# A change to a kernel

A Trainium2 kernel in raw Bass. Each change is traced through the code before it is run; then its result is given, and at the end why.

## The inputs

From the reference program:

~~~python
kernel_name = 'mk_adj_resnorm_d2_adj_r2_4769e9'
~~~

The reference program's inputs, by name, type and shape:

~~~text
x: float32 [32, 256, 128]
adj: int32 [32, 256, 256]
L0_gnn_W: float32 [128, 128]
L0_gnn_b: float32 [128]
L0_gnn_a: float32 [64, 1]
L1_gnn_W1: float32 [64, 128]
L1_gnn_b1: float32 [64]
L1_gnn_g1: float32 [64]
L1_gnn_be1: float32 [64]
L1_gnn_W2: float32 [1, 64]
L1_gnn_b2: float32 [1]
L1_gnn_Wg: float32 [128, 128]
L1_gnn_bg: float32 [128]
L1_gnn_gg: float32 [128]
L1_gnn_beg: float32 [128]
L1_gnn_Wt: float32 [128, 256]
L1_gnn_bt: float32 [128]
~~~

## The kernel

This version passes the check below. Parts that the changes do not touch are left out, as marked.

~~~python
from contextlib import ExitStack
import concourse.bass as bass
from concourse import mybir
ALU = mybir.AluOpType
ACT = mybir.ActivationFunctionType
AX = mybir.AxisListType
F32 = mybir.dt.float32
I32 = mybir.dt.int32
P = 128
EPS = 1e-5
MASKED = -float(2 ** 53)
ABS_BITS = 0x7FFFFFFF
def gnn_pair_kernel(nc, x, adj, W0, b0, a0, W1, b1, g1, be1, W2, b2, Wg, bg, gg, beg, Wt, bt, out):
    B, N, C = x.shape
    O = W1.shape[0]
    DH = a0.shape[0] // 2
    H = C // DH
    NT = N // P
    TILES = B * NT
    HALF = N // 2
    RING = N + HALF
    GI = 16
    CH = GI * HALF
    BANK = 512
    CHUNKS = N // GI
    PAIRS = CHUNKS // 2
    ND = 4
    HC = CH // 2
    NREC = B * PAIRS * 4
    SUMS, SQUARES = B * 192, B * 192 + B * PAIRS
    WIN = 2 * (PAIRS - 1)
    assert N == 2 * P and C == P and 2 * O == P and CHUNKS == 16 and HC == 2 * BANK
    scratch = nc.dram_tensor("ring_scores", (B, N * HALF), F32)
    kept = nc.dram_tensor("kept_h", (B, PAIRS, P, HC), F32)
    with ExitStack() as ctx:
# ... lines 36 to 39 left out
        def sem(name):
            return ctx.enter_context(nc.semaphore(name))
        rows = sb("rows", [P, TILES, C])
        ring = sb("ring", [P, B * RING])
        yt = sb("yt", [P, B * N])
        diff = sb("diff", [P, ND, CH])
        hcopy = sb("hcopy", [P, 4, HC])
        habs = sb("habs", [P, 4, HC])
        ident = sb("ident", [P, P])
        w1t = sb("w1t", [P, O])
        w0v = sb("w0v", [P, C + H])
        wgt = sb("wgt", [P, P])
        wtt = sb("wtt", [P, 2, P])
        par = sb("par", [P, 64])
# ... lines 54 to 56 left out
        adjt = sb("adjt", [P, 2, NT * N], I32)
# ... lines 58 to 62 left out
        btb = sb("btb", [P, C])
        small = sb("small", [P, 64])
        em = [ring[:, q * 2048:(q + 1) * 2048] for q in range(2)]
        ex = [ring[:, 4096 + q * 2048:4096 + (q + 1) * 2048] for q in range(2)]
        pt = ring[:, 8192:8192 + NT * H * N].rearrange("p (t h n) -> p t h n", t=NT, h=H)
# ... lines 68 to 75 stand in the diff
        ablk, b0col, b0b = diff[:, 2, 768:776], diff[:, 2, 776:777], diff[:, 2, 896:1024]
        biasrow = diff[:, 2, 1024:1024 + C + H]
        wraw = diff[:, 3, 0:512].rearrange("p (k n) -> p k n", k=4)
        l0s = [diff[:, 3, 512 + q * 64:576 + q * 64].rearrange("p (k t h) -> p k t h", k=8, t=NT) for q in range(2)]
        sring = sb("sring", [P, BANK])
        prob = sb("prob", [P, NT, N])
        probt = sb("probt", [P, NT, N])
        agg = sb("agg", [P, NT, C])
        aggt = sb("aggt", [P, N])
        keptb = diff[:, 2:4, :].rearrange("p a (b n) -> p (a b) n", b=2)
        ys = [diff[:, q, 0:512] for q in range(2)]
        yz = [diff[:, q, 512:1024] for q in range(2)]
        xs = [diff[:, q, 1024:1536] for q in range(2)]
        onorm = [diff[:, 2 + q, 0:512] for q in range(2)]
        ps = [pb(f"ps{i}", [P, 2 * BANK]) for i in range(4)]
        ejp = ps[0][:, :].rearrange("p (h n) -> p h n", h=H)
        xtp = ps[1][:, 0:256]
        hp = ps[1][:, 0:NT * (C + H)].rearrange("p (t n) -> p t n", t=NT)
# ... lines 94 to 101 stand in the diff
        agp = ps[3][:, BANK:BANK + 256]
        yp = ps[3][:, BANK + 256:2 * BANK]
        w_loaded = sem("w_loaded")
        ident_zero = sem("ident_zero")
        ident_done = sem("ident_done")
# ... lines 107 to 119 left out
        mask_ready = sem("mask_ready")
        xit_ready = sem("xit_ready")
        xit_copied = sem("xit_copied")
        ej_ready = sem("ej_ready")
# ... lines 124 to 126 left out
        em_ready = sem("em_ready")
        mj_ready = sem("mj_ready")
        l0_small = sem("l0_small")
        bias_ready = sem("bias_ready")
        exp_done = sem("exp_done")
        pmax_done = sem("pmax_done")
        pt_ready = sem("pt_ready")
        pt_copied = sem("pt_copied")
# ... lines 135 to 140 stand in the diff
        ln_small = sem("ln_small")
        ln_var = sem("ln_var")
        ln_sqrt = sem("ln_sqrt")
        ln_ready = sem("ln_ready")
        ln_row = sem("ln_row")
# ... lines 146 to 150 left out
        h_ready = sem("h_ready")
        even_done = sem("even_done")
        st_sum = sem("st_sum")
        odd_done = sem("odd_done")
# ... lines 155 to 167 left out
        b_h = sem("b_h")
        b_copy = sem("b_copy")
        b_kept = sem("b_kept")
        sr_ready = sem("sr_ready")
# ... lines 172 to 210 left out
        def pair_windows(b, j):
            k, tp = j // 2, j % 2
            base = b * RING + 2 * HALF // 2 * tp + 8 * k
            step = HALF // 2
            xj = ring_ap(base + 1, [[step, 2], [1, 8], [1, HALF]])
            xi_ = ring_ap(base, [[step, 2], [1, 8], [0, HALF]])
            return xj, xi_
        def chunk4(buf):
# ... lines 219 to 221 left out
        def _(sp):
            rows_in = x.rearrange("b n c -> (b n) c").rearrange("(t p) c -> p t c", p=P)
            def load_l0(b, q):
                if not isinstance(b, int) or b >= 2:
                    sp.wait_ge(xit_ready, b - 1)
                    sp.wait_ge(em_ready, 2 * b - 2)
# ... lines 228 to 235 left out
            with sp.Fori(2, B - 1, 2) as b:
                load_l0(b, 0)
                load_l0(b + 1, 1)
            def keep(b, k):
                sp.wait_ge(kept_copied, b * PAIRS + k + 1)
                sp.dma_start(kept[b, k, :, :], hcopy[:, k % 4, :]).then_inc(kept_stored[k % 4], 16)
            with sp.Fori(0, B) as b:
                for k in range(PAIRS):
                    keep(b, k)
            for q in range(4):
                sp.wait_ge(kept_stored[q], 16 * B * PAIRS // 4)
            sp.wait_ge(params_ready, 1)
            def load_kept(b, k, free):
                if not free:
                    sp.wait_ge(sr_ready, b * PAIRS + k - 3)
# ... lines 251 to 256 left out
            def store_scores(b):
                sp.wait_ge(sr_copied, b + 1)
                for t in range(4):
                    sp.dma_start(scratch[b, t * (N // 4) * HALF:(t + 1) * (N // 4) * HALF].rearrange("(p n) -> p n", p=16),
                                 sring[32 * t:32 * t + 16, :]).then_inc(sr_stored, 16)
            def load_blocks(b, first):
# ... lines 263 to 267 left out
                base = b * (N * HALF)
                for n, (off, width) in enumerate([(0, P - 1), (P - 1, P), (P * (HALF - 1) + N - 1, P),
                                                  (P * (HALF - 1) + P - 1, P)]):
                    dst = ub[:, n, P - width:P]
                    sp.dma_start(dst, bass.AP(scratch, base + off, [[HALF - 1, P], [1, width]])).then_inc(u_loaded, 16)
            def graph(b, lead=False, first=False):
                for k in range(PAIRS):
                    load_kept(b, k, lead and k < 4)
                    if not lead:
                        if k == 3:
                            load_adj2(b - 1, first)
                        if k == 4:
                            store_scores(b - 1)
                        if k == 6:
                            load_blocks(b - 1, first)
            graph(0, lead=True)
            graph(1, first=True)
            with sp.Fori(2, B) as b:
                graph(b)
# ... lines 287 to 293 left out
            with sp.Fori(0, TILES // 4 - 1, 2) as g:
# ... lines 295 to 299 left out
        def _(pool):
            nc.gpsimd.memset(ident[:, :], 0.0).then_inc(ident_zero, 1)
            pool.wait_ge(ident_zero, 1)
            nc.gpsimd.affine_select(out=ident[:, :], in_=ident[:, :], compare_op=ALU.not_equal, fill=1.0, base=0,
                                    pattern=[[-1, P]], channel_multiplier=1).then_inc(ident_done, 1)
            nc.gpsimd.memset(band[:, :, :], 1.0).then_inc(band_one, 1)
            pool.wait_ge(band_one, 1)
            for n, (base, cm, step) in enumerate([(-1, -1, 1), (0, 1, -1), (-1, 1, -1), (-1, -1, 1)]):
                last = nc.gpsimd.affine_select(out=band[:, n, :], in_=band[:, n, :], compare_op=ALU.is_ge, fill=0.0,
# ... lines 309 to 314 stand in the diff
            with pool.Fori(0, TILES // 4 - 1, 2) as g:
                keep_rows(g, 0)
                keep_rows(g + 1, 1)
            def mask_blocks(b):
                pool.wait_ge(u_loaded, 64 * (b + 1))
                nc.gpsimd.tensor_tensor(ub[:, :, :], ub[:, :, :], band[:, :, :], ALU.mult).then_inc(u_masked, 1)
            with pool.Fori(0, B) as b:
                mask_blocks(b)
            def x_part(g, q):
                if not isinstance(g, int) or g >= 2:
                    pool.wait_ge(o_ready, g - 1)
                nc.gpsimd.tensor_copy(xs[q].rearrange("p (b n) -> p b n", b=2),
                                      ring_ap(g * 2 * RING, [[RING, 2], [1, N]])).then_inc(xs_ready, 1)
            pool.wait_ge(y_copied, B)
            pool.wait_ge(b_h, B * PAIRS)
            x_part(0, 0)
            x_part(1, 1)
            with pool.Fori(2, TILES // 4 - 1, 2) as g:
# ... lines 333 to 335 left out
        def _(act):
            act.dma_start(w0raw, W0).then_inc(w_loaded, 16)
            act.dma_start(wraw[0:O, 0, :], W1).then_inc(w_loaded, 16)
# ... lines 339 to 341 left out
            for h in range(H):
                act.dma_start(ablk[DH * h:DH * (h + 1), h:h + 1], a0[0:DH, :]).then_inc(a_loaded, 16)
                act.dma_start(ablk[DH * h:DH * (h + 1), H + h:H + h + 1], a0[DH:2 * DH, :]).then_inc(a_loaded, 16)
# ... lines 345 to 347 left out
            for col, v in enumerate([b1, g1, be1]):
                for half in range(2):
                    act.dma_start(par[half * O:(half + 1) * O, col:col + 1],
                                  v.rearrange("(n a) -> n a", a=1)).then_inc(par_loaded, 16)
            for half in range(2):
                act.dma_start(par[half * O:(half + 1) * O, 3:4], W2.rearrange("a n -> n a")).then_inc(par_loaded, 16)
            act.dma_start(par[:, 4:5], b2.rearrange("(a n) -> a n", a=1).to_broadcast([P, 1])).then_inc(par_loaded, 16)
            for col, v in ((5, bg), (6, gg), (7, beg)):
                act.dma_start(par[:, col:col + 1], v.rearrange("(n a) -> n a", a=1)).then_inc(par_loaded, 16)
            def transposed_x(b, q):
                act.wait_ge(xit_ready, b + 1)
                nc.scalar.activation(xit[q], xtp, ACT.Copy).then_inc(xit_copied, 1)
            def exps(b, q, first=False):
# ... lines 361 to 363 left out
                for t in range(NT):
                    for h in range(H):
                        c = slice(t * 1024 + h * N, t * 1024 + (h + 1) * N)
                        nc.scalar.activation(ex[q][:, c], em[q][:, c], ACT.Exp, bias=l0s[q][:, 4, t, h:h + 1])
                        last = nc.scalar.activation(em[q][:, c], em[q][:, c], ACT.Exp, scale=0.2,
                                                    bias=l0s[q][:, 5, t, h:h + 1])
                    last.then_inc(exp_done, 1)
            def copy_weights(b, first=False):
                for t in range(NT):
                    act.wait_ge(pt_ready, 2 * b + t + 1)
                    if not first:
                        act.wait_ge(out_ready, b)
# ... lines 376 to 398 stand in the diff
                act.wait_ge(ln_tr, g + 1)
                src = ps[q][:, 0:BANK].rearrange("p (b n) -> p b n", b=2)
                nc.scalar.activation(ring_ap(g * 2 * RING, [[RING, 2], [1, N]]), src, ACT.Copy)
                nc.scalar.activation(ring_ap(g * 2 * RING + N, [[RING, 2], [1, HALF]]), src[:, :, 0:HALF],
                                     ACT.Copy).then_inc(ln_copied, 1)
            with act.Fori(0, TILES // 4 - 1, 2) as g:
                to_ring(g, 0)
                to_ring(g + 1, 1)
            def absolute(n, j):
                act.wait_ge(sub_done, n + 1)
                nc.scalar.activation(diff[:, j % ND, :], diff[:, j % ND, :], ACT.Abs).then_inc(abs_done, 1)
            def odd_sums(b, k, first=False):
                act.wait_ge(h_ready, b * CHUNKS + 2 * k + 2)
                if not (first and k < 4):
# ... lines 413 to 421 stand in the diff
                    for j in (2 * k + 2, 2 * k + 3):
                        absolute(b * CHUNKS + j, j)
                    odd_sums(b, k, first)
            absolute(0, 0)
            absolute(1, 1)
            graph_sums(0, first=True)
            with act.Fori(1, B) as b:
                graph_sums(b)
            act.wait_ge(even_done, B * PAIRS)
            means = bass.AP(yt, 1, [[B * N, P], [3, NREC]])
            m2 = bass.AP(yt, 2, [[B * N, P], [3, NREC]])
            junk = habs[:, 0, 0:NREC]
            act.wait_ge(odd_done, B * PAIRS)
            nc.scalar.activation(junk, m2, ACT.Copy, accum_out=par[:, 16:17]).then_inc(st_act, 1)
            act.wait_ge(st_small, 2)
            act.wait_ge(st_act, 1)
            nc.scalar.activation(junk, means, ACT.Square, bias=par[:, 18:19], accum_out=par[:, 19:20]).then_inc(st_act, 1)
            act.wait_ge(st_small, 14)
            nc.scalar.activation(par[:, 36:37], par[:, 35:36], ACT.Sqrt).then_inc(st_act, 1)
            act.wait_ge(st_small, 18)
            nc.scalar.activation(par[:, 41:42], par[:, 39:40], ACT.Abs).then_inc(st_act, 1)
            act.wait_ge(params_ready, 1)
            for q in range(4):
                act.wait_ge(kept_stored[q], 16 * B * PAIRS // 4)
            def evacuate(b, k, lead=False):
                n = b * PAIRS + k
                act.wait_ge(b_h, n + 1)
                if not (lead and k < 2):
                    act.wait_ge(sr_ready, n - 1)
# ... lines 451 to 456 stand in the diff
            def take_scores(b, first):
                act.wait_ge(sr_ready, PAIRS * (b + 1))
                if not first:
                    act.wait_ge(sr_stored, 64 * b)
                nc.scalar.activation(sring[:, :], srp, ACT.Copy).then_inc(sr_copied, 1)
            def exponentials(b):
                act.wait_ge(sc_max, b + 1)
                for t in range(NT):
                    last = nc.scalar.activation(prob[:, t, :], prob[:, t, :], ACT.Exp, bias=small[:, 2 + t:3 + t],
                                                accum_out=small[:, 4 + t:5 + t])
                last.then_inc(prob_ready, 1)
            def probs_out(b):
                act.wait_ge(probt_ready, b + 1)
                nc.scalar.activation(probt[:, :, :], ppt.rearrange("p (t n) -> p t n", t=NT), ACT.Copy).then_inc(probt_copied, 1)
            def aggt_out(b):
                act.wait_ge(aggt_ready, b + 1)
                nc.scalar.activation(aggt[:, :], agp, ACT.Copy).then_inc(aggt_copied, 1)
            def y_out(b):
# ... lines 475 to 485 stand in the diff
                        if k == 7:
                            probs_out(b - 1)
                        if k == 2 and not first:
# ... lines 489 to 498 stand in the diff
            exponentials(B - 1)
            probs_out(B - 1)
            aggt_out(B - 1)
            y_out(B - 1)
# ... lines 503 to 505 left out
            def norm_y(g, q, first=False):
                if not first:
                    act.wait_ge(ys_ready, g - 1)
                nc.scalar.activation(yz[q], bass.AP(yt, g * BANK, [[B * N, P], [1, BANK]]), ACT.Identity,
                                     scale=small[:, 12:13], bias=small[:, 13:14]).then_inc(ys_z, 1)
            norm_y(0, 0, True)
            norm_y(1, 1, True)
            with act.Fori(2, TILES // 4 - 1, 2) as g:
# ... lines 514 to 518 left out
        def _(pe):
            pe.wait_ge(ident_done, 1)
            pe.wait_ge(w_loaded, 64)
            tw = ps[0]
            nc.tensor.transpose(tw[:, 0:P], w0raw, ident[:, :])
            nc.tensor.transpose(tw[:, P:P + O], wraw[0:O, 0, :], ident[0:O, 0:O])
            nc.tensor.transpose(tw[:, 2 * P:3 * P], wraw[:, 1, :], ident[:, :])
            nc.tensor.transpose(tw[:, 3 * P:4 * P], wraw[:, 2, :], ident[:, :])
            nc.tensor.transpose(tw[:, 4 * P:5 * P], wraw[:, 3, :], ident[:, :]).then_inc(wt_ready, 1)
            pe.wait_ge(w_copied, 1)
            pe.wait_ge(a_loaded, 16 * (2 * H + 1))
            nc.tensor.matmul(ps[1][:, 0:2 * H], w0tr, ablk, start=True, stop=True).then_inc(v_ready, 1)
            pe.wait_ge(cb_copied, 1)
            nc.tensor.matmul(ps[1][:, 512:512 + H], vjb[:, 0, :], ablk[:, 0:H], start=True, stop=False)
            nc.tensor.matmul(ps[1][:, 512:512 + H], vjb[:, 0, :], ablk[:, H:2 * H], start=False, stop=True).then_inc(cb_ready, 1)
            pe.wait_ge(v_copied, 1)
            def front(b, q, first=False):
                pe.wait_ge(xi_loaded[q], 8 * (b - q) + 16)
                if not first:
                    pe.wait_ge(ei_ready, b)
                for t in range(NT):
                    last = nc.tensor.transpose(xtp[:, t * P:(t + 1) * P], xi[q][:, t, :], ident[:, :])
                last.then_inc(xit_ready, 1)
                pe.wait_ge(xit_copied, b + 1)
                for t in range(NT):
                    last = nc.tensor.matmul(hp[:, t, :], xit[q][:, t * P:(t + 1) * P], w0v[:, :], start=True, stop=True)
                last.then_inc(hp_ready, 1)
                if not first:
                    pe.wait_ge(em_ready, 2 * b)
                for h in range(H):
                    last = nc.tensor.matmul(ejp[:, h, :], vjb[:, h, :], xit[q], start=True, stop=True)
                last.then_inc(ej_ready, 1)
            def transpose_weights(b, q, first=False):
                for t in range(NT):
                    pe.wait_ge(pmax_done, 2 * b + t + 1)
                    if not first:
                        pe.wait_ge(pt_copied, 2 * b + t - 1)
                    for jt in range(NT):
                        for h in range(H):
                            c = t * 1024 + h * N + jt * P
                            last = nc.tensor.transpose(ptp[t][:, jt * 512 + h * P:jt * 512 + (h + 1) * P],
                                                       ex[q][:, c:c + P], ident[:, :])
                    last.then_inc(pt_ready, 1)
            def weighted_sums(b, q, first=False):
# ... lines 563 to 566 left out
                else:
                    pe.wait_ge(row_ready, b)
                for dst, values in ((outp, True), (denp, False)):
                    for jt in range(NT):
                        for h in range(H):
                            w = hval[q][:, jt, h * DH:(h + 1) * DH] if values else ones
                            last = nc.tensor.matmul(dst[h * DH:(h + 1) * DH, :], w, pt[:, jt, h, :],
# ... lines 574 to 597 stand in the diff
            weighted_sums(B - 2, 0)
            sums_to_rows(B - 2)
            transpose_weights(B - 1, 1)
            weighted_sums(B - 1, 1)
            sums_to_rows(B - 1)
            def transpose_rows(g, q, first=False):
# ... lines 604 to 606 left out
                for t in range(4):
                    last = nc.tensor.transpose(ps[q][:, t * P:(t + 1) * P], onorm[q][:, t * P:(t + 1) * P], ident[:, :])
                last.then_inc(ln_tr, 1)
            transpose_rows(0, 0, True)
            transpose_rows(1, 1, True)
            with pe.Fori(2, TILES // 4 - 1, 2) as g:
# ... lines 613 to 630 stand in the diff
                for j in range(CHUNKS):
                    stat_chunk(b, j)
            for j in range(2):
                stat_chunk(B, j)
            pe.wait_ge(st_small, 3)
            nc.tensor.matmul(ps[2][:, 0:1], diag[:, :], par[:, 17:18], start=True, stop=True).then_inc(st_pe, 1)
            pe.wait_ge(st_small, 10)
            nc.tensor.matmul(ps[2][:, 512:514], diag[:, :], par[:, 28:30], start=True, stop=True).then_inc(st_pe, 1)
            pe.wait_ge(st_small, 21)
            nc.tensor.matmul(ps[2][:, 0:2], agg[0:O, 0, :], par[0:O, 42:44], start=True, stop=True).then_inc(st_pe, 1)
            pe.wait_ge(params_ready, 1)
            def score_products(k):
                for w in (wlin, wabs):
                    for t in range(4):
                        if w is wabs:
                            src = habs[:, 2 * (k % 2) + t // 2, :]
                        else:
                            src = keptb[:, k % 4, :] if t // 2 else hcopy[:, k % 2, :]
                        last = nc.tensor.matmul(srp[32 * t:32 * t + 32, :], w[:, WIN - 2 * k:WIN - 2 * k + 32],
                                                src[:, (t % 2) * BANK:(t % 2 + 1) * BANK],
                                                start=(k == 0 and w is wlin), stop=(k == PAIRS - 1 and w is wabs),
                                                skip_group_check=True)
                last.then_inc(sr_ready, 1)
            def pair(b, k, lead=False):
                n = b * PAIRS + k
# ... lines 656 to 662 stand in the diff
                    if k == 1 and not lead:
                        pe.wait_ge(sr_copied, b)
                    score_products((k - 1) % PAIRS)
            def scores(b):
                pe.wait_ge(u_masked, b + 1)
                nc.tensor.matmul(scp[:, 0:256], ident[:, :], ub[:, 0:2, :], start=True, stop=False, skip_group_check=True)
                nc.tensor.matmul(scp[:, 256:512], ident[:, :], ub[:, 2:4, :], start=False, stop=False, skip_group_check=True)
                for n, m in enumerate((0, 2, 1, 3)):
                    nc.tensor.matmul(scp[:, n * P:(n + 1) * P], ub[:, m, :], ident[:, :], start=False, stop=False,
                                     skip_group_check=True)
                for n in (0, 3):
                    last = nc.tensor.matmul(scp[:, n * P:(n + 1) * P], ident[:, :], diag[:, :], start=False, stop=(n == 3),
                                            skip_group_check=True)
                last.then_inc(sc_ready, 1)
            def transpose_probs(b):
                pe.wait_ge(prob_ready, b + 1)
                for t in range(NT):
                    for jt in range(NT):
                        last = nc.tensor.transpose(ppt[:, jt * N + t * P:jt * N + (t + 1) * P],
                                                   prob[:, t, jt * P:(jt + 1) * P], ident[:, :])
# ... lines 683 to 691 left out
            def transpose_agg(b):
                pe.wait_ge(agg_copied, b + 1)
                for t in range(NT):
                    last = nc.tensor.transpose(agp[:, t * P:(t + 1) * P], agg[:, t, :], ident[:, :])
# ... lines 696 to 699 left out
            def graph(b, lead=False, first=False):
                for k in range(PAIRS):
                    pair(b, k, lead)
                    if not lead:
                        if k == 5:
                            scores(b - 1)
                        if k == 7:
                            transpose_probs(b - 1)
                        if k == 0 and not first:
                            aggregate(b - 2)
                        if k == 2 and not first:
                            transpose_agg(b - 2)
                        if k == 3 and not first:
                            second_projection(b - 2)
            graph(0, lead=True)
            graph(1, first=True)
            with pe.Fori(2, B) as b:
                graph(b)
            pe.wait_ge(b_copy, B * PAIRS)
            pe.wait_ge(b_kept, B * PAIRS)
            score_products(PAIRS - 1)
# ... lines 721 to 728 left out
            def output(g, q, first=False):
# ... lines 730 to 733 left out
                for t in range(4):
                    nc.tensor.matmul(ps[q][:, t * C:(t + 1) * C], xs[q][:, t * P:(t + 1) * P], wtt[:, 0, :],
                                     start=True, stop=False)
                    last = nc.tensor.matmul(ps[q][:, t * C:(t + 1) * C], ys[q][:, t * P:(t + 1) * P], wtt[:, 1, :],
# ... lines 738 to 741 left out
            with pe.Fori(2, TILES // 4 - 1, 2) as g:
# ... lines 743 to 745 left out
        def _(dve):
# ... lines 747 to 751 left out
            dve.wait_ge(a_loaded, 16 * (2 * H + 1))
            v.tensor_copy(vjb[:, 0, :], bass.AP(b0col.tensor, b0col.offset, [list(b0col.ap[0]), [0, P]])).then_inc(cb_copied, 1)
            dve.wait_ge(wt_ready, 1)
            tw = ps[0]
            v.tensor_copy(w0tr, tw[:, 0:P]).then_inc(w_copied, 1)
            v.tensor_copy(w1t[:, :], tw[:, P:P + O])
# ... lines 758 to 763 left out
            v.tensor_copy(w0v[:, C:C + H], ps[1][:, 0:H])
            v.tensor_copy(vjb, bass.AP(ps[1], H, [[2 * BANK, P], [1, H], [0, P]]))
            v.tensor_copy(biasrow[:, C:C + H], ps[1][:, 512:512 + H])
            dve.wait_ge(b0b_loaded, 16)
            v.tensor_copy(biasrow[:, 0:C], b0b).then_inc(v_copied, 1)
            dve.wait_ge(v_copied, 1)
            def bcast(ap, dims):
                return bass.AP(ap.tensor, ap.offset, [list(ap.ap[0])] + dims)
            def front(b, q, first=False):
                k = l0s[q]
# ... lines 774 to 792 stand in the diff
                    c = slice(t * 1024, (t + 1) * 1024)
                    v.tensor_tensor(ex[q][:, c], ex[q][:, c], em[q][:, c], ALU.max).then_inc(pmax_done, 1)
            def maxima(b, q, first=False):
                k = l0s[q]
                for t in range(NT):
                    dve.wait_ge(em_ready, 2 * b + t + 1)
                    v.tensor_reduce(k[:, 1, t, :], em[q][:, t * 1024:(t + 1) * 1024].rearrange("p (h n) -> p h n", h=H),
# ... lines 800 to 802 left out
                v.tensor_tensor(k[:, 2], k[:, 0], k[:, 1], ALU.add).then_inc(l0_small, 1)
# ... lines 804 to 808 left out
                v.scalar_tensor_tensor(out=k[:, 7], in0=k[:, 2], scalar=0.2, in1=k[:, 3], op0=ALU.mult,
                                       op1=ALU.subtract).then_inc(l0_small, 1)
                dve.wait_ge(l0_small, 4 * b + 4)
                if not first:
                    dve.wait_ge(exp_done, 2 * b - 2)
# ... lines 814 to 828 stand in the diff
                    v.bn_stats(bass.AP(row_stat, (NT * b + t) * 6, [[TILES * 6, P], [1, 6]]),
                               bass.AP(rows, (NT * b + t) * C, [[TILES * C, P], [1, C]])).then_inc(row_stats, 1)
            front(0, 0, True)
            maxima(0, 0, True)
            front(1, 1, True)
            weights(0, 0)
            maxima(1, 1, True)
            dve.wait_ge(rows_loaded, 64)
# ... lines 837 to 852 stand in the diff
                me, mo = row_stat[:, :, 1], row_stat[:, :, 4]
                ve, vo = row_stat[:, :, 2], row_stat[:, :, 5]
                v.tensor_tensor(mu[:, :], me, mo, ALU.add).then_inc(done, 1)
                v.tensor_tensor(rstd[:, :], ve, vo, ALU.add).then_inc(done, 1)
                v.tensor_tensor(me, me, mo, ALU.subtract).then_inc(done, 1)
                dve.wait_ge(done, base + 3)
                v.tensor_tensor(me, me, me, ALU.mult).then_inc(done, 1)
                v.tensor_scalar(rstd[:, :], rstd[:, :], 1.0 / C, EPS, ALU.mult, ALU.add).then_inc(done, 1)
                v.tensor_scalar(mu[:, :], mu[:, :], 0.5, None, ALU.mult).then_inc(done, 1)
                dve.wait_ge(done, base + 6)
                v.scalar_tensor_tensor(out=rstd[:, :], in0=me, scalar=0.25, in1=rstd[:, :], op0=ALU.mult,
                                       op1=ALU.add).then_inc(ready, 1)
# ... lines 865 to 867 left out
            v.reciprocal(rstd[:, :], rstd[:, :]).then_inc(ln_ready, 1)
# ... lines 869 to 880 left out
            with dve.Fori(2, TILES // 4 - 1, 2) as g:
# ... lines 882 to 886 left out
            def subtract(b, j):
                xj, xi_ = pair_windows(b, j)
                v.tensor_tensor(chunk4(diff[:, j % ND, :]), xj, xi_, ALU.subtract).then_inc(sub_done, 1)
            def subtract_half(j):
                off = j * (B // 2) * RING
                v.tensor_tensor(diff[:, j % ND, :].rearrange("p (g i) -> p g i", i=HALF),
                                ring_ap(off + HALF, [[RING, B // 2], [1, HALF]]),
                                ring_ap(off, [[RING, B // 2], [1, HALF]]), ALU.subtract).then_inc(sub_done, 1)
            def even_statistics(b, k):
# ... lines 896 to 902 stand in the diff
                dve.wait_ge(h_ready, B * CHUNKS + j + 1)
                for bank in range(2):
                    last = v.bn_stats(half_stat[:, 2 * j + bank, :], hps[j][:, bank * BANK:(bank + 1) * BANK])
                last.then_inc(half_done, 1)
            def graph_stats(b, first=False, last=False):
                for k in range(PAIRS):
                    for j in (2 * k + 2, 2 * k + 3):
                        if not (first and j < 4):
                            dve.wait_ge(h_ready, b * CHUNKS + j - 3)
                        if j < CHUNKS:
                            subtract(b, j)
                        elif last:
# ... lines 915 to 917 left out
                        if j % 2 == 0:
                            even_statistics(b, k)
                            if first and k == 0:
                                dve.wait_ge(even_done, 1)
                                v.tensor_scalar(par[:, 53:54], yt[:, 1:2], -1.0, None, ALU.mult).then_inc(shift_ready, 1)
# ... lines 923 to 925 left out
            with dve.Fori(1, B - 1) as b:
# ... lines 927 to 931 left out
            dve.wait_ge(odd_done, B * PAIRS)
            col = [par[:, i:i + 1] for i in range(64)]
            HALVES = float(NREC * 256)
            n128 = float(B * P // 2)
            NF = float(B * N * N)
# ... lines 937 to 939 left out
            v.tensor_reduce(col[20], bass.AP(yt, 1, [[B * N, P], [3, NREC]]), AX.X, ALU.add)
            v.tensor_reduce(col[48], yt[:, SUMS:SUMS + B * PAIRS], AX.X, ALU.add)
            v.tensor_reduce(col[49], yt[:, SQUARES:SQUARES + B * PAIRS], AX.X, ALU.add).then_inc(done, 1)
# ... lines 943 to 946 left out
            for half in range(2):
                v.tensor_copy(diag[0:O, half * O:(half + 1) * O], ident[0:O, 0:O])
            at(2)
            v.scalar_tensor_tensor(out=col[17], in0=col[50], scalar=0.25, in1=col[54], op0=ALU.mult, op1=ALU.add)
            v.tensor_tensor(col[52], col[50], col[53], ALU.add)
            for half in range(2):
                last = v.tensor_copy(diag[O:P, half * O:(half + 1) * O], ident[O:P, O:P])
            last.then_inc(done, 1)
            v.bn_aggr(par[:, 22:24], prob[:, 0, 0:24]).then_inc(done, 1)
            dve.wait_ge(st_pe, 1)
            v.tensor_copy(col[24], ps[2][:, 0:1]).then_inc(done, 1)
            at(5)
            v.tensor_tensor(col[25], col[18], col[24], ALU.add)
# ... lines 960 to 968 left out
            v.scalar_tensor_tensor(out=col[30], in0=col[19], scalar=256.0, in1=col[16], op0=ALU.mult, op1=ALU.add)
            v.scalar_tensor_tensor(out=col[55], in0=col[25], scalar=HALVES, in1=col[49], op0=ALU.mult, op1=ALU.add)
            v.tensor_tensor(col[51], col[51], col[52], ALU.subtract)
            v.tensor_tensor(col[31], col[27], col[23], ALU.add)
            v.tensor_scalar(col[29], col[26], -2.0 * n128, None, ALU.mult).then_inc(done, 1)
            at(9)
            v.scalar_tensor_tensor(out=col[55], in0=col[51], scalar=HALVES, in1=col[55], op0=ALU.mult,
                                   op1=ALU.add).then_inc(st_sum, 1)
            dve.wait_ge(st_sum, 1)
            v.tensor_tensor(col[30], col[30], col[55], ALU.add).then_inc(st_sum, 1)
            dve.wait_ge(st_sum, 2)
            v.scalar_tensor_tensor(out=col[28], in0=col[31], scalar=-n128, in1=col[30], op0=ALU.mult,
                                   op1=ALU.add).then_inc(done, 1)
            dve.wait_ge(st_pe, 2)
            v.tensor_tensor(col[32], col[24], col[24], ALU.mult)
            v.scalar_tensor_tensor(out=col[33], in0=col[24], scalar=-float(B * N), in1=ps[2][:, 513:514], op0=ALU.mult,
                                   op1=ALU.add).then_inc(done, 1)
            at(11)
            v.tensor_scalar(col[33], col[33], 1.0 / NF, None, ALU.mult)
            v.tensor_scalar(col[34], ps[2][:, 512:513], 2.0 / NF, EPS, ALU.mult, ALU.add).then_inc(done, 1)
# ... lines 989 to 992 left out
            v.tensor_tensor(col[37], col[33], col[24], ALU.add).then_inc(done, 1)
# ... lines 994 to 998 left out
            v.reciprocal(col[36], col[36]).then_inc(done, 1)
# ... lines 1000 to 1005 left out
            v.tensor_tensor(col[39], col[40], col[2], ALU.add).then_inc(done, 1)
            v.tensor_scalar(col[44], col[3], 0.505, None, ALU.mult)
            v.tensor_scalar(col[45], col[3], 0.495, None, ALU.mult)
            v.tensor_copy(agg[0:O, 0, :], bass.AP(par, 3, [[64, O], [0, P]])).then_inc(done, 1)
# ... lines 1010 to 1020 left out
            v.tensor_copy(col[47], ps[2][:, 1:2]).then_inc(done, 1)
            at(22)
            v.tensor_scalar(diag[:, :], ident[:, :], col[47], None, ALU.mult).then_inc(params_ready, 1)
            dve.wait_ge(params_ready, 1)
            def differences(b, k):
                xj, xi_ = pair_windows(b, 2 * k)
                v.tensor_tensor(chunk4(diff[:, k % 2, :]), xj, xi_, ALU.subtract).then_inc(b_sub, 1)
            def absolutes(b, k):
                dve.wait_ge(b_sub, b * PAIRS + k + 1)
                bits = diff[:, k % 2, :].bitcast(I32)
                v.tensor_scalar(bits, bits, ABS_BITS, None, ALU.bitwise_and).then_inc(b_abs, 1)
            def mask_scores(b):
                dve.wait_ge(adj2_loaded, 16 * (b + 1))
                mneg = adjt[:, 0, :].bitcast(F32)
                v.tensor_scalar(mneg, adjt[:, 0, :], 0, MASKED, ALU.is_le, ALU.mult).then_inc(mask2_ready, 1)
            def masked(b):
                dve.wait_ge(sc_ready, b + 1)
                dve.wait_ge(mask2_ready, b + 1)
                mneg = adjt[:, 0, :].bitcast(F32)
                v.scalar_tensor_tensor(out=prob[:, :, :].rearrange("p t n -> p (t n)"), in0=scp, scalar=col[46], in1=mneg,
                                       op0=ALU.add, op1=ALU.add).then_inc(sc_masked, 1)
# ... lines 1042 to 1045 left out
            def normalise_agg(b):
                dve.wait_ge(prob_ready, b + 1)
                v.reciprocal(small[:, 6:8], small[:, 4:6]).then_inc(den_ready, 1)
# ... lines 1049 to 1053 left out
            def y_statistics(b):
                dve.wait_ge(y_copied, b + 1)
                v.bn_stats(bass.AP(row_stat, b * 6, [[TILES * 6, P], [1, 6]]),
                           bass.AP(yt, b * N, [[B * N, P], [1, N]])).then_inc(y_stats, 1)
            def graph_scores(b, lead=False, first=False, last=False):
                for k in range(PAIRS):
                    dve.wait_ge(b_h, b * PAIRS + k + 1)
# ... lines 1061 to 1092 left out
            v.tensor_scalar(small[:, 9:10], small[:, 17:18], EPS, None, ALU.add).then_inc(d_small, 1)
            dve.wait_ge(d_sqrt, 1)
            v.reciprocal(small[:, 11:12], small[:, 10:11]).then_inc(d_small, 1)
            dve.wait_ge(d_small, 3)
            v.tensor_tensor(small[:, 12:13], small[:, 11:12], par[:, 6:7], ALU.mult).then_inc(d_small, 1)
# ... lines 1098 to 1100 left out
            v.tensor_tensor(small[:, 13:14], par[:, 7:8], small[:, 14:15], ALU.subtract).then_inc(d_par, 1)
            v.tensor_tensor(rows[:, :, :], rows[:, :, :], bass.AP(btb, 0, [[C, P], [0, TILES], [1, C]]), ALU.add).then_inc(d_small, 1)
# ... lines 1103 to 1109 left out
            def residual(g, q):
                dve.wait_ge(o_ready, g + 1)
                dst = bass.AP(rows, g * 4 * C, [[TILES * C, P], [1, 4 * C]])
                v.tensor_tensor(dst, ps[q][:, 0:BANK], dst, ALU.add).then_inc(r_ready, 1)
# ... lines 1114 to 1130 left out
            v.reciprocal(rstd[:, :], rstd[:, :]).then_inc(d_lnready, 1)
# ... lines 1132 to 1163 left out
~~~

## The check

Each version is built for the chip and then run in the instruction-level simulator with its race detector on. The run must end, and the outputs must be finite and agree with the reference within bounds. A version can fail by a data race, a semaphore race, a deadlock, NaN or inf, wrong values, a read of memory that it has not written, or a refusal by the build. The simulator fills memory that was never written with NaN and refuses most reads of bytes that still belong to an earlier tile.

## Change 1, to the kernel above

~~~diff
--- before.py
+++ after.py
@@ -68,8 +68,10 @@
         xi = [diff[:, 0, q * 256:(q + 1) * 256].rearrange("p (t c) -> p t c", t=NT) for q in range(2)]
         xit = [diff[:, 0, 512 + q * 256:512 + (q + 1) * 256] for q in range(2)]
         hval = [diff[:, 0, 1024 + q * 256:1280 + q * 256].rearrange("p (t c) -> p t c", t=NT) for q in range(2)]
-        rden = diff[:, 1, 0:N]
-        attn = diff[:, 1, N:2 * N]
+        sums = diff[:, 1, 0:2 * N]
+        attn = diff[:, 1, 768:768 + N]
+        rden = diff[:, 1, 560:560 + NT * H]
+        first_of_head = diff[:, 1, 576:576 + H]
         ones = diff[:, 1, 512:544]
         vjb = diff[:, 2, 0:H * P].rearrange("p (h n) -> p h n", h=H)
         w0raw, w0tr = diff[:, 2, 512:640], diff[:, 2, 640:768]
@@ -94,8 +96,9 @@
         outp = ps[1][:, 512:768]
         denp = ps[1][:, 768:1024]
         rowp = ps[1][:, 512:768]
+        denr = ps[1][:, 768:768 + NT * H]
         ptp = [ps[2], ps[3]]
-        hps = [ps[0], ps[1]]
+        hps = ps
         srp = ps[2][:, 0:BANK]
         scp = ps[2][:, BANK:2 * BANK]
         ppt = ps[3][:, 0:BANK]
@@ -135,6 +138,9 @@
         out_ready = sem("out_ready")
         rden_ready = sem("rden_ready")
         attn_ready = sem("attn_ready")
+        sums_copied = sem("sums_copied")
+        pick_ready = sem("pick_ready")
+        pick_zero = sem("pick_zero")
         rowt_ready = sem("rowt_ready")
         row_ready = sem("row_ready")
         row_stats = sem("row_stats")
@@ -309,6 +315,10 @@
                                                base=base, pattern=[[step, P]], channel_multiplier=cm)
             last.then_inc(band_ready, 1)
             nc.gpsimd.memset(ub[:, :, :], 0.0).then_inc(ub_zero, 1)
+            nc.gpsimd.memset(first_of_head, 0.0).then_inc(pick_zero, 1)
+            pool.wait_ge(pick_zero, 1)
+            nc.gpsimd.affine_select(out=first_of_head, in_=first_of_head, compare_op=ALU.not_equal, fill=1.0, base=0,
+                                    pattern=[[-DH, H]], channel_multiplier=1).then_inc(pick_ready, 1)
             def keep_rows(g, q):
                 pool.wait_ge(ln_row, g + 1)
                 nc.gpsimd.tensor_copy(rows[:, bass.ds(g * 4, 4), :], onorm[q].rearrange("p (t c) -> p t c", t=4)).then_inc(ln_stored, 1)
@@ -376,23 +386,33 @@
                     nc.scalar.activation(pt[:, :, :, t * P:(t + 1) * P],
                                          ptp[t][:, :].rearrange("p (j h n) -> p j h n", j=NT, h=H),
                                          ACT.Copy).then_inc(pt_copied, 1)
+            def copy_sums(b, first=False):
+                act.wait_ge(out_ready, b + 1)
+                if not first:
+                    act.wait_ge(rowt_ready, b)
+                nc.scalar.activation(sums, ps[1][:, 512:1024], ACT.Copy).then_inc(sums_copied, 1)
             transposed_x(0, 0)
             transposed_x(1, 1)
             exps(0, 0, True)
+            transposed_x(2, 0)
             copy_weights(0, True)
-            transposed_x(2, 0)
             exps(1, 1, True)
             with act.Fori(2, B - 3, 2) as b:
                 for q in range(2):
+                    copy_sums(b + q - 2, isinstance(b, int) and b + q == 2)
+                    transposed_x(b + q + 1, 1 - q)
                     copy_weights(b + q - 1)
-                    transposed_x(b + q + 1, 1 - q)
                     exps(b + q, q)
+            copy_sums(B - 4)
+            transposed_x(B - 1, 1)
             copy_weights(B - 3)
-            transposed_x(B - 1, 1)
             exps(B - 2, 0)
+            copy_sums(B - 3)
             copy_weights(B - 2)
             exps(B - 1, 1)
+            copy_sums(B - 2)
             copy_weights(B - 1)
+            copy_sums(B - 1)
             act.wait_ge(ln_var, 1)
             nc.scalar.activation(rstd[:, :], rstd[:, :], ACT.Sqrt).then_inc(ln_sqrt, 1)
             def to_ring(g, q):
@@ -413,9 +433,9 @@
                     act.wait_ge(kept_stored[k % 4], 32 * b + 16 * (k // 4))
                 if first and k == 0:
                     act.wait_ge(shift_ready, 1)
-                nc.scalar.activation(hcopy[:, k % 4, :], hps[1][:, :], ACT.Identity,
+                nc.scalar.activation(hcopy[:, k % 4, :], hps[2 * (k % 2) + 1][:, :], ACT.Identity,
                                      accum_out=bass.AP(yt, SUMS + b * PAIRS + k, [[B * N, P], [1, 1]])).then_inc(kept_copied, 1)
-                nc.scalar.activation(habs[:, k % 4, :], hps[1][:, :], ACT.Square, bias=par[:, 53:54],
+                nc.scalar.activation(habs[:, k % 4, :], hps[2 * (k % 2) + 1][:, :], ACT.Square, bias=par[:, 53:54],
                                      accum_out=bass.AP(yt, SQUARES + b * PAIRS + k, [[B * N, P], [1, 1]])).then_inc(odd_done, 1)
             def graph_sums(b, first=False):
                 for k in range(PAIRS):
@@ -451,6 +471,10 @@
                 nc.scalar.activation(hcopy[:, k % 2, :], hps[k % 2][:, :], ACT.Copy)
                 nc.scalar.activation(habs[:, 2 * (k % 2), :], hps[k % 2][:, :], ACT.Abs, scale=par[:, 38:39],
                                      bias=par[:, 39:40]).then_inc(b_copy, 1)
+            def kept_absolutes(b, k, lead=False):
+                n = b * PAIRS + k
+                if not (lead and k < 2):
+                    act.wait_ge(sr_ready, n - 1)
                 act.wait_ge(kept_loaded[k % 4], 32 * b + 16 * (k // 4) + 16)
                 nc.scalar.activation(habs[:, 2 * (k % 2) + 1, :], keptb[:, k % 4, :], ACT.Abs, scale=par[:, 38:39],
                                      bias=par[:, 39:40]).then_inc(b_kept, 1)
@@ -475,11 +499,15 @@
                 act.wait_ge(y_ready, b + 1)
                 nc.scalar.activation(bass.AP(yt, b * N, [[B * N, P], [1, N]]), yp, ACT.Identity,
                                      bias=par[:, 5:6]).then_inc(y_copied, 1)
-            def graph(b, lead=False, first=False):
+            def graph(b, lead=False, first=False, last=False):
                 for k in range(PAIRS):
                     evacuate(b, k, lead)
+                    if k < PAIRS - 1:
+                        kept_absolutes(b, k + 1, lead)
+                    elif not last:
+                        kept_absolutes(b + 1, 0)
                     if not lead:
-                        if k == 1:
+                        if k == 0:
                             take_scores(b - 1, first)
                         if k == 6:
                             exponentials(b - 1)
@@ -489,10 +517,12 @@
                             aggt_out(b - 2)
                         if k == 3 and not first:
                             y_out(b - 2)
+            kept_absolutes(0, 0, True)
             graph(0, lead=True)
             graph(1, first=True)
-            with act.Fori(2, B) as b:
+            with act.Fori(2, B - 1) as b:
                 graph(b)
+            graph(B - 1, last=True)
             take_scores(B - 1, False)
             aggt_out(B - 2)
             y_out(B - 2)
@@ -574,24 +604,28 @@
                                                     start=(jt == 0), stop=(jt == NT - 1))
                 last.then_inc(out_ready, 1)
             def sums_to_rows(b):
-                pe.wait_ge(attn_ready, b + 1)
-                for t in range(NT):
-                    last = nc.tensor.transpose(rowp[:, t * P:(t + 1) * P], attn[:, t * P:(t + 1) * P], ident[:, :])
+                pe.wait_ge(sums_copied, b + 1)
+                for t in range(NT):
+                    nc.tensor.transpose(rowp[:, t * P:(t + 1) * P], sums[:, t * P:(t + 1) * P], ident[:, :])
+                for t in range(NT):
+                    last = nc.tensor.matmul(denr[:, t * H:(t + 1) * H], sums[:, N + t * P:N + (t + 1) * P], first_of_head,
+                                            start=True, stop=True)
                 last.then_inc(rowt_ready, 1)
+            pe.wait_ge(pick_ready, 1)
             front(0, 0, True)
             front(1, 1)
+            front(2, 0)
             transpose_weights(0, 0, True)
-            front(2, 0)
             weighted_sums(0, 0, True)
             with pe.Fori(2, B - 3, 2) as b:
                 for q in range(2):
                     sums_to_rows(b + q - 2)
+                    front(b + q + 1, 1 - q)
                     transpose_weights(b + q - 1, 1 - q)
-                    front(b + q + 1, 1 - q)
                     weighted_sums(b + q - 1, 1 - q)
             sums_to_rows(B - 4)
+            front(B - 1, 1)
             transpose_weights(B - 3, 1)
-            front(B - 1, 1)
             weighted_sums(B - 3, 1)
             sums_to_rows(B - 3)
             transpose_weights(B - 2, 0)
@@ -613,18 +647,18 @@
                 transpose_rows(g, 0)
                 transpose_rows(g + 1, 1)
             pe.wait_ge(ln_copied, TILES // 4)
-            def project(j):
+            def project(j, buf):
                 for m in range(4):
                     half, bank = m % 2, m // 2
-                    last = nc.tensor.matmul(hps[j % 2][half * O:(half + 1) * O, bank * BANK:(bank + 1) * BANK],
+                    last = nc.tensor.matmul(hps[buf][half * O:(half + 1) * O, bank * BANK:(bank + 1) * BANK],
                                             w1t[:, :], diff[:, j % ND, m * BANK:(m + 1) * BANK], start=True, stop=True)
                 return last
             def stat_chunk(b, j, first=False):
                 n, m = b * CHUNKS + j, b * PAIRS + j // 2
                 pe.wait_ge(abs_done, n + 1)
-                if not (first and j < 2):
-                    pe.wait_ge(odd_done if j % 2 else even_done, m)
-                project(j).then_inc(h_ready, 1)
+                if not (first and j < 4):
+                    pe.wait_ge(odd_done if j % 2 else even_done, m - 1)
+                project(j, j % 4).then_inc(h_ready, 1)
             for j in range(CHUNKS):
                 stat_chunk(0, j, True)
             with pe.Fori(1, B) as b:
@@ -656,7 +690,7 @@
                 pe.wait_ge(b_abs, n + 1)
                 if not (lead and k < 2):
                     pe.wait_ge(b_copy, n - 1)
-                project(k % 2).then_inc(b_h, 1)
+                project(k % 2, k % 2).then_inc(b_h, 1)
                 if k or not lead:
                     pe.wait_ge(b_copy, n)
                     pe.wait_ge(b_kept, n)
@@ -774,19 +808,19 @@
                 dve.wait_ge(adj_loaded[q], 8 * (b - q) + 16)
                 mneg = adjt[:, q, :].bitcast(F32)
                 v.tensor_scalar(mneg, adjt[:, q, :], 0, MASKED, ALU.is_le, ALU.mult).then_inc(mask_ready, 1)
+                dve.wait_ge(ej_ready, b + 1)
+                dve.wait_ge(mask_ready, b + 1)
+                if not first:
+                    dve.wait_ge(pmax_done, 2 * b - 2)
+                for t in range(NT):
+                    v.tensor_tensor(em[q][:, t * 1024:(t + 1) * 1024].rearrange("p (h n) -> p h n", h=H), ejp,
+                                    bcast(mneg[:, t * N:(t + 1) * N], [[0, H], [1, N]]), ALU.add).then_inc(em_ready, 1)
                 dve.wait_ge(hp_ready, b + 1)
                 if not first:
                     dve.wait_ge(out_ready, b - 1)
                 v.tensor_tensor(hval[q], hp[:, :, 0:C], bcast(biasrow, [[0, NT], [1, C]]), ALU.add).then_inc(hval_ready, 1)
                 v.tensor_tensor(k[:, 0], hp[:, :, C:C + H], bcast(biasrow[:, C:C + H], [[0, NT], [1, H]]),
                                 ALU.add).then_inc(ei_ready, 1)
-                dve.wait_ge(ej_ready, b + 1)
-                dve.wait_ge(mask_ready, b + 1)
-                if not first:
-                    dve.wait_ge(pmax_done, 2 * b - 2)
-                for t in range(NT):
-                    v.tensor_tensor(em[q][:, t * 1024:(t + 1) * 1024].rearrange("p (h n) -> p h n", h=H), ejp,
-                                    bcast(mneg[:, t * N:(t + 1) * N], [[0, H], [1, N]]), ALU.add).then_inc(em_ready, 1)
             def weights(b, q):
                 for t in range(NT):
                     dve.wait_ge(exp_done, 2 * b + t + 1)
@@ -814,15 +848,15 @@
                 v.tensor_tensor(k[:, 4], k[:, 6], k[:, 1], ALU.subtract)
                 v.scalar_tensor_tensor(out=k[:, 5], in0=k[:, 1], scalar=-0.2, in1=k[:, 7], op0=ALU.mult,
                                        op1=ALU.add).then_inc(bias_ready, 1)
-            def normalise_sums(b):
-                dve.wait_ge(out_ready, b + 1)
-                v.reciprocal(rden, denp).then_inc(rden_ready, 1)
-                dve.wait_ge(rden_ready, b + 1)
-                v.tensor_tensor(attn, outp, rden, ALU.mult).then_inc(attn_ready, 1)
             def add_rows(b):
                 dve.wait_ge(rowt_ready, b + 1)
+                v.reciprocal(rden, denr).then_inc(rden_ready, 1)
+                dve.wait_ge(rden_ready, b + 1)
+                v.tensor_tensor(attn.rearrange("p (h d) -> p h d", d=DH), rowp.rearrange("p (h d) -> p h d", d=DH),
+                                bcast(rden, [[1, NT * H], [0, DH]]), ALU.mult).then_inc(attn_ready, 1)
+                dve.wait_ge(attn_ready, b + 1)
                 both = bass.AP(rows, NT * C * b, [[TILES * C, P], [1, NT * C]])
-                v.tensor_tensor(both, both, rowp, ALU.add).then_inc(row_ready, 1)
+                v.tensor_tensor(both, both, attn, ALU.add).then_inc(row_ready, 1)
             def row_statistics(b):
                 dve.wait_ge(row_ready, b + 1)
                 for t in range(NT):
@@ -837,16 +871,13 @@
             with dve.Fori(2, B - 1, 2) as b:
                 for q in range(2):
                     front(b + q, q)
-                    normalise_sums(b + q - 2)
                     weights(b + q - 1, 1 - q)
                     add_rows(b + q - 2)
                     maxima(b + q, q)
                     row_statistics(b + q - 2)
-            normalise_sums(B - 2)
             weights(B - 1, 1)
             add_rows(B - 2)
             row_statistics(B - 2)
-            normalise_sums(B - 1)
             add_rows(B - 1)
             row_statistics(B - 1)
             def row_moments(base, done, ready):
@@ -896,7 +927,7 @@
                 dve.wait_ge(h_ready, b * CHUNKS + 2 * k + 1)
                 for bank in range(2):
                     dst = bass.AP(yt, b * (PAIRS * 12) + (2 * k + bank) * 6, [[B * N, P], [1, 6]])
-                    last = v.bn_stats(dst, hps[0][:, bank * BANK:(bank + 1) * BANK])
+                    last = v.bn_stats(dst, hps[2 * (k % 2)][:, bank * BANK:(bank + 1) * BANK])
                 last.then_inc(even_done, 1)
             half_stat = prob[:, 0, 0:24].rearrange("p (n s) -> p n s", s=6)
             def half_statistics(j):
~~~

### Trace

1. Hunks in order.
- Views in `diff[:,1]`: `sums` 0:512, `rden` 560:568, `first_of_head` 576:580, `attn` 768:1024.
- `denr` in ps[1] columns 768:776; `hps = ps`, four buffers.
- Three semaphores; Pool builds `first_of_head`.
- ACT gains `copy_sums`, and `transposed_x` moves ahead of `copy_weights`.
- `odd_sums` reads `hps[2*(k%2)+1]`.
- `evacuate` splits off `kept_absolutes`, run one pair ahead; `take_scores` moves from k=1 to k=0; the last graph is peeled.
- PE: `sums_to_rows` is rewritten and `front` moves ahead of `transpose_weights`.
- `project(j, buf)`; `stat_chunk` waits for `m - 1`.
- DVE: `front` does `em` before `hval`; `normalise_sums` is folded into `add_rows`; `even_statistics` reads `hps[2*(k%2)]`.

2. Views. ejp fits 1024 columns with N=256, so H=4, DH=32, NT*H=8. `ones` is 512:544, so 0:512, 512:544, 560:568, 576:580 and 768:1024 are disjoint. xit and hval lie in `diff[:,0]`. Nothing overlaps.

3. Who writes `first_of_head` before PE reads it? Pool's memset, `pool.wait_ge(pick_zero, 1)`, then affine_select with value p - 32h, filling 1 where that is 0. PE runs `pe.wait_ge(pick_ready, 1)` before `front(0,...)`. Pool's earlier printed waits concern only its own memsets, so PE is released.

4. Is the arithmetic right? `denp` rows 32h..32h+31 repeat head h's denominator, since `ones` is 32 columns wide. The matmul `sums[:, N+tP:...]`.T @ `first_of_head` gives den[32h, i] at column t*4+h. `rowp` column t*128+32h+d matches `"p (h d)"` with 8 groups, and `bcast(rden, [[1, 8],[0, 32]])` uses group t*4+h. Dividing after the transpose equals dividing before it. Shapes agree at [128,8,32].

5. Operand legality: ACT reads PSUM ps[1][512:1024], one bank, into SBUF. The DVE multiply has one PSUM input, `rowp`; the other is SBUF. PE takes both operands from SBUF. Pool touches SBUF only. The transposes and the `denr` matmuls share a bank but each overwrites its own columns with nothing accumulating, so clearing has_written bits costs nothing.

6. Ordering on ps[1] bank 1 and `sums`. `weighted_sums(b)` increments out_ready; `copy_sums(b)` waits out_ready b+1; PE waits sums_copied b+1 before overwriting; DVE waits rowt_ready b+1; the next `weighted_sums` waits `row_ready, b`. row_ready follows attn_ready, which follows both PSUM reads. `sums` is rewritten only after rowt_ready b. At the first trip that wait is 0 and passes, with nothing earlier to protect. Meanwhile PE's `front` writes ps[1] columns 0:264, bank 0. Each pair has a chain.

7. `rden` and `attn` are guarded by rden_ready and attn_ready before use. Their rewrite for b+1 needs rowt_ready b+2, which descends from row_ready b+1. `subtract` later reuses `diff[:,1]`; DVE has by then waited rowt_ready B in `add_rows(B-1)`, after PE's last read of `sums` and `first_of_head`.

8. Does the new order deadlock in the lead? PE: front 0, 1, 2, tw0, ws0. front(2) needs ei_ready 2 and em_ready 4, both from DVE front(1), which precedes weights(0). It also needs xit_copied 3: ACT does `transposed_x(2, 0)` after exps(0), which needs only maxima(0). tw0 then needs pmax_done 1 and 2 from weights(0). copy_weights(0) follows, then ws0 gives out_ready 1.

9. Middle trip n=3. PE sums(1) needs copy_sums(1), out_ready 2. ws(1) needed row_ready 1 (add_rows(0), DVE trip 2) and pmax_done 3, 4 (weights(1), DVE trip 2). DVE front(3) needs ej_ready 4, which PE's front(3) gave in trip 2 after ei_ready 3 and em_ready 6 from DVE front(2). Its `out_ready, b - 1` = 2 is the same ws(1). add_rows(1) needs copy_sums(1), behind exps(2), which needs maxima(2) from DVE trip 2. No cycle.

10. Last trips. PE loop ends at n=B-3, having done front(B-2) and ws(B-4). The tail is sums(B-4), front(B-1), tw(B-3), ws(B-3), then the rest. ACT mirrors it: copy_sums(B-4), transposed_x(B-1), copy_weights(B-3), exps(B-2), copy_sums(B-3). Every b gets one copy_sums and one sums_to_rows.

11. Does moving `em` ahead of `ei_ready` expose k[:,0] or hp? PE's next front waits ei_ready before writing xtp/hp, and em_ready before ejp, separately. `maxima` reads k[:,0] after its own later reduces; lines 800 to 802 are left out, so a wait there is not visible. The Trainium skill's VectorE page says a DVE read right after its producer may be stale, and that one intervening DVE op removes it; two reduces over 1024 elements intervene. They also wait em_ready, now incremented before k[:,0]'s writer. The writer's order against the reader thus leans on a left-out wait: a wait before the add for the reduces' increments would cover it, since DVE is strict FIFO. That k[:,1] dependency needs a wait regardless.

12. Statistics buffers. Chunk j=2k goes to buffer 2*(k%2), chunk 2k+1 to 2*(k%2)+1, and 16 chunks keep the phase across graphs. Chunk j overwrites j-4, pair m-2, needing a count of m-1: exactly the wait. j=4 in graph 0 waits for 1. Half chunks at B use buffers 0 and 1, last used by chunks 12 and 13 (pair 8B-2), wait 8B-1. `half_statistics` reads hps[0], hps[1].

13. After that PE writes `ps[2][:, 0:1]`, where chunk 14 of graph B-1 was read by DVE, and the tail no longer waits even_done 8B. Is it ordered? `pe.wait_ge(st_small, 3)`: the printed `done` counts on DVE come after `dve.wait_ge(odd_done, B * PAIRS)`, so after DVE's even statistics. Chunk 15 in ps[3] is covered by the same odd_done wait.

14. Score phase. `kept_absolutes(n+1)` waits sr_ready n, given by PE pair n, which needs b_copy n and b_kept n, both already issued. At graph b, k=0: evacuate, kept_absolutes(b,1) waits 8b, take_scores waits 8b. Then k=1: kept_absolutes(b,2) waits 8b+1, needing PE past `sr_copied, b`; the take at k=0 has supplied it. Left at k=1 it would have hung.

15. habs slot 2*(k%2)+1 is rewritten after products n-2 by sr_ready n-1. kept_loaded for (b+1,0) asks 32(b+1)+16; SP's load waits only sr_ready 8b+5. At k=6, kept_absolutes(b,7) needs SP's load 7, behind load_blocks(b-1), whose printed inputs precede exponentials. At k=7, (b+1,0) precedes probs_out and does not depend on it. The peeled last graph gives b_kept 8B in total.

16. Weighing. No fault was found. The riskiest new access is PE's write of `ps[2]` after the four-buffer statistics, closed by `pe.wait_ge(st_small, 3)`; next is the kept prefetch, closed by `if k == 0: take_scores`. The left-out waits in `maxima` leave a small risk of a race. The version is expected to pass.

Verdict before the run: it passes the check (chance of passing: 85 in 100).

### Result

The version passed the check.

## Why change 1 passed

A near version deadlocked:

~~~text
DeadlockException: Deadlock detected!
simulate(): machine quiescent with 47 timeline(s) still parked — deadlock:
  core 0 I-1123: parked on SemWait { wait: SyncWait { sync_type: semaphore, id: 178, ant_name: Some("sr_ready"), wait_mode: sem_ge_imm, wait_value: Some(9), wait_reg: None }, receive_overhead_ns: 4 }
  core 0 I-203: parked on SemWait { wait: SyncWait { sync_type: semaphore, id: 178, ant_name: Some("sr_ready"), wait_mode: sem_ge_imm, wait_value: Some(9), wait_reg: None }, receive_overhead_ns: 0 }
[cut]
~~~

From that version to this one:

~~~diff
--- before.py
+++ after.py
@@ -508,5 +508,5 @@
                         kept_absolutes(b + 1, 0)
                     if not lead:
-                        if k == 1:
+                        if k == 0:
                             take_scores(b - 1, first)
                         if k == 6:
~~~

The easiest place to break is the early `kept_absolutes`. For pair n it waits for `sr_ready` n-1, and ACT now issues it for pair n+1 right after evacuating pair n.

The near version's code took the previous graph's scores at `if k == 1:`, after that prefetch. In `graph(1, first=True)` at k=1, `kept_absolutes(1, 2)` has n=10 and waits for `sr_ready` 9. PE's ninth increment comes from `pair(1, 1)`, which first runs `pe.wait_ge(sr_copied, b)` with b=1. Only `take_scores(0)` gives that count, and it stood behind the parked wait on the same in-order queue. Both printed parked waits ask for `sr_ready` 9. One is likely this one; the other is likely SP's `load_kept(1, 4)`, since 8+4-3 is 9. The message names no engine.

With `if k == 0:`, `kept_absolutes(1, 1)` and `take_scores(0)` both wait for `sr_ready` 8. `pair(1, 0)` gives that without waiting for `sr_copied`, because its check needs `k == 1`; the `b_copy` 8 and `b_kept` 8 that it needs come from graph 0. So `sr_copied` reaches 1 before ACT asks for 9. The rule, that a wait must not stand ahead of its own supplier on one queue, comes from the code and the message.

The trace in hindsight. Step 14 decided it: it derived the wait for 8b+1 and said "Left at k=1 it would have hung", which the near run bears out with value 9 at b=1. 

Some steps rest on left-out lines. Step 11 leans on a left-out wait before the add in `maxima`; the passing run reported no race there. Step 13 takes the printed `done` to be `st_small`, though the naming is not printed; the run likewise reported no race on `ps[2]`. Step 15 also leans on the unprinted start of `load_blocks`, and the run shows that no hang arises. These results are the simulator's; a run on the chip is not run.

To carry over. When a prefetch is moved one iteration earlier on an in-order queue, compute the count it waits for, find what the producer needs first, and check that no such supplier stands behind the prefetch on its own queue.
